# GATv2 softmax stage: additive start mask, masking moved to GpSimd and overlapped, max and exp split in pieces, and an even share of the weighting

A Trainium2 kernel in raw Bass, reviewed for correctness before it was run.

## The reference

~~~python
import numpy as np
import jax
import jax.numpy as jnp
def _softmax(x, axis=-1):
    return jax.nn.softmax(x, axis=axis)
def _gelu(x):
    return jax.nn.gelu(x, approximate=True)
def _silu(x):
    return jax.nn.silu(x)
def _sigmoid(x):
    return jax.nn.sigmoid(x)
def _layernorm(x, axis=-1, eps=1e-05):
    m = jnp.mean(x, axis=axis, keepdims=True)
    v = jnp.var(x, axis=axis, keepdims=True)
    return (x - m) / jnp.sqrt(v + eps)
def _scatter_add(tgt, idx, src, axis=0):
    return tgt.at[idx].add(src)
def _segment_sum(src, seg, n):
    return jax.ops.segment_sum(src, seg, n)
kernel_name = 'mk_gnn_resnorm_d2_gnn_r32_97d25c'
def setup_inputs(seed: int=0):
    np.random.seed(seed)
    _w = jnp.asarray
    def _rec_inputs():
        import jax
        import jax.numpy as jnp
        _gk = jax.random.key(seed)
        x = -0.0002117 + 1 * jax.random.normal(jax.random.fold_in(_gk, 1), (3125, 256), jnp.float32)
        src = jax.random.randint(jax.random.fold_in(_gk, 2), (50000,), 0, 3125, jnp.int32)
        dst = jax.random.randint(jax.random.fold_in(_gk, 3), (50000,), 0, 3125, jnp.int32)
        _o = jnp.argsort(dst, stable=True)
        src = src[_o]
        dst = dst[_o]
        edge_weight = jax.random.uniform(jax.random.fold_in(_gk, 13), (50000,), jnp.float32, 0.0, 1)
        return (x, src, dst, edge_weight)
    x, src, dst, edge_weight = _rec_inputs()
    def _L0_gnn_setup():
        import jax, jax.numpy as jnp
        import numpy as np
        N = 3125
        E = 100000
        F_IN = 256
        F_OUT = 256
        key = jax.random.key(seed)
        k1, k2, k3, k4, k5 = jax.random.split(key, 5)
        x = jax.random.normal(k1, (N, F_IN), dtype=jnp.float32)
        edge_row = jax.random.randint(k2, (E,), 0, N, dtype=jnp.int32)
        edge_col = jax.random.randint(k3, (E,), 0, N, dtype=jnp.int32)
        edge_val = jax.random.uniform(k4, (E,), dtype=jnp.float32)
        W = jax.random.normal(k5, (2 * F_IN, F_OUT), dtype=jnp.float32) * (1.0 / np.sqrt(2 * F_IN))
        b = jnp.zeros((F_OUT,), dtype=jnp.float32)
        return {'x': x, 'edge_row': edge_row, 'edge_col': edge_col, 'edge_val': edge_val, 'W': W, 'b': b}
    _L0_gnn_all = _L0_gnn_setup()
    _L0_gnn_in = {k: v for k, v in _L0_gnn_all.items() if k in ('W', 'b')}
    del _L0_gnn_all
    def _L1_gnn_setup():
        import jax, jax.numpy as jnp
        import numpy as np
        N = 50000
        D = 256
        H = 8
        C = D // H
        E = 12500
        NEG_SLOPE = 0.2
        def _gatv2_layer(x, src, dst, Wl, Wr, att, b):
            n = x.shape[0]
            xl = (x @ Wl).reshape(n, H, C)
            xr = (x @ Wr).reshape(n, H, C)
            e = jax.nn.leaky_relu(xl[src] + xr[dst], NEG_SLOPE)
            score = jnp.einsum('ehc,hc->eh', e, att)
            smax = jax.ops.segment_max(score, dst, num_segments=n)
            ex = jnp.exp(score - smax[dst])
            denom = jax.ops.segment_sum(ex, dst, num_segments=n)
            alpha = ex / jnp.maximum(denom[dst], 1e-16)
            out = jax.ops.segment_sum(alpha[:, :, None] * xl[src], dst, num_segments=n)
            return out.reshape(n, H * C) + b
        key = jax.random.key(seed)
        ks = jax.random.split(key, 12)
        inp = {'edge_index': jax.random.randint(ks[0], (2, E), 0, N, dtype=jnp.int64) if jax.config.jax_enable_x64 else jax.random.randint(ks[0], (2, E), 0, N), 'node_embedding': jax.random.normal(ks[1], (N, D), jnp.float32) * 0.1}
        for i in range(2):
            inp[f'Wl{i}'] = jax.random.normal(ks[2 + 4 * i], (D, D), jnp.float32) / np.sqrt(D).astype(np.float32)
            inp[f'Wr{i}'] = jax.random.normal(ks[3 + 4 * i], (D, D), jnp.float32) / np.sqrt(D).astype(np.float32)
            inp[f'att{i}'] = jax.random.normal(ks[4 + 4 * i], (H, C), jnp.float32) / np.sqrt(C).astype(np.float32)
            inp[f'b{i}'] = jnp.zeros((D,), jnp.float32)
        return inp
    _L1_gnn_all = _L1_gnn_setup()
    _L1_gnn_in = {k: v for k, v in _L1_gnn_all.items() if k in ('Wl0', 'Wr0', 'att0', 'b0', 'Wl1', 'Wr1', 'att1', 'b1')}
    del _L1_gnn_all
    return {'x': x, 'src': src, 'dst': dst, 'edge_weight': edge_weight, 'L0_gnn_W': _L0_gnn_in['W'], 'L0_gnn_b': _L0_gnn_in['b'], 'L1_gnn_Wl0': _L1_gnn_in['Wl0'], 'L1_gnn_Wr0': _L1_gnn_in['Wr0'], 'L1_gnn_att0': _L1_gnn_in['att0'], 'L1_gnn_b0': _L1_gnn_in['b0'], 'L1_gnn_Wl1': _L1_gnn_in['Wl1'], 'L1_gnn_Wr1': _L1_gnn_in['Wr1'], 'L1_gnn_att1': _L1_gnn_in['att1'], 'L1_gnn_b1': _L1_gnn_in['b1']}
def reference(x, src, dst, edge_weight, L0_gnn_W, L0_gnn_b, L1_gnn_Wl0, L1_gnn_Wr0, L1_gnn_att0, L1_gnn_b0, L1_gnn_Wl1, L1_gnn_Wr1, L1_gnn_att1, L1_gnn_b1):
    import jax
    import jax.numpy as jnp
    def _L0_gnn_ref(x, edge_row, edge_col, edge_val, W, b):
        import jax, jax.numpy as jnp
        import numpy as np
        N = 3125
        E = 100000
        F_IN = 256
        F_OUT = 256
        gathered = edge_val[:, None] * x[edge_col]
        support = jax.ops.segment_sum(gathered, edge_row, num_segments=N)
        h = jnp.concatenate([x, support], axis=1)
        out = h @ W + b
        return jax.nn.relu(out)
    def _L1_gnn_ref(edge_index, node_embedding, Wl0, Wr0, att0, b0, Wl1, Wr1, att1, b1):
        import jax, jax.numpy as jnp
        import numpy as np
        N = 50000
        D = 256
        H = 8
        C = D // H
        E = 12500
        NEG_SLOPE = 0.2
        def _gatv2_layer(x, src, dst, Wl, Wr, att, b):
            n = x.shape[0]
            xl = (x @ Wl).reshape(n, H, C)
            xr = (x @ Wr).reshape(n, H, C)
            e = jax.nn.leaky_relu(xl[src] + xr[dst], NEG_SLOPE)
            score = jnp.einsum('ehc,hc->eh', e, att)
            smax = jax.ops.segment_max(score, dst, num_segments=n)
            ex = jnp.exp(score - smax[dst])
            denom = jax.ops.segment_sum(ex, dst, num_segments=n)
            alpha = ex / jnp.maximum(denom[dst], 1e-16)
            out = jax.ops.segment_sum(alpha[:, :, None] * xl[src], dst, num_segments=n)
            return out.reshape(n, H * C) + b
        n = node_embedding.shape[0]
        loops = jnp.arange(n, dtype=edge_index.dtype)
        src = jnp.concatenate([edge_index[0], loops])
        dst = jnp.concatenate([edge_index[1], loops])
        x = node_embedding
        for Wl, Wr, att, b in ((Wl0, Wr0, att0, b0), (Wl1, Wr1, att1, b1)):
            tmp = _gatv2_layer(x, src, dst, Wl, Wr, att, b)
            x = x + jax.nn.gelu(tmp, approximate=False)
        return x
    edge_index = jnp.stack([src, dst])
    x = _layernorm(x + _L0_gnn_ref(x, src, dst, edge_weight, L0_gnn_W, L0_gnn_b), axis=-1)
    x = _layernorm(x + _L1_gnn_ref(edge_index, x, L1_gnn_Wl0, L1_gnn_Wr0, L1_gnn_att0, L1_gnn_b0, L1_gnn_Wl1, L1_gnn_Wr1, L1_gnn_att1, L1_gnn_b1), axis=-1)
    return x
_drawn_inputs = setup_inputs
def setup_inputs(seed=0):
    import zlib
    import numpy as np
    out = dict(_drawn_inputs(seed))
    spreads = {'L0_gnn_b': (0.0, 0.1), 'L1_gnn_b0': (0.0, 0.1), 'L1_gnn_b1': (0.0, 0.304)}
    factors = {}
    for name, (base, spread) in spreads.items():
        noise = np.random.default_rng([zlib.crc32(name.encode()), seed]).standard_normal(out[name].shape)
        drawn = base * np.exp(spread * noise) if base else spread * noise
        out[name] = jnp.asarray(drawn.astype(out[name].dtype))
    for name, factor in factors.items():
        out[name] = (out[name] * factor).astype(out[name].dtype)
    return out
~~~

## The kernel before

This version passed the check below.

Parts that the change does not touch are left out, as marked.

~~~python
import concourse.bass as bass
from concourse import mybir
from contextlib import ExitStack
FP32 = mybir.dt.float32
BF16 = mybir.dt.bfloat16
I32 = mybir.dt.int32
ALU = mybir.AluOpType
ACT = mybir.ActivationFunctionType
AX = mybir.AxisListType.X
P = 128
N, D, H, E = 3125, 256, 8, 50000
C = D // H
NT = -(-N // P)
NP = NT * P
TAIL = N - (NT - 1) * P
NB = -(-E // P)
EB = NB + 1
EP = EB * P
CHUNKS = P // H
NI = -(-(NB + NT - 1) // CHUNKS) * CHUNKS
RUN = NI // CHUNKS
G = 4
NG = NI // G
IR = NI // G
NJ = NT - 1
VS = EB // G + NJ
VD = NG + NJ
XW = D + H
RW = D + 2 * H
UW = D + 1
BIG = 1.0e30
NO_EDGE_DST = float(NP + 800)
NOWHERE = -5000.0
SKIP = 60000.0
PIECES = 5
SLOPE = 0.2
EPS = 1e-5
LAST_EDGES = E - (P - 1) * EB
# ... lines 39 to 47 left out
def build(nc, x, src, dst, edge_weight, W0, b0, gat, out):
    top = ExitStack()
    def sb(name, shape, dt):
        return top.enter_context(nc.sbuf_tensor(name, shape, dt))
    def dram(name, shape, dt):
        return nc.dram_tensor(name, shape, dt)
# ... lines 54 to 61 left out
    def stage():
# ... lines 63 to 70 left out
        def sem(name):
            sems.append(nc.alloc_semaphore(name=f"s{k}_{name}"))
            return sems[-1]
        ps = lambda name, shape: ctx.enter_context(nc.psum_tensor(f"p{k}_{name}", shape, FP32))
        return ctx, sem, ps
    with top:
# ... lines 77 to 95 left out
        X = sb("X", [P, NT * D], FP32)
        Xv = X[:, :].rearrange("p (t d) -> p t d", d=D)
        gath = sb("gath", [P, 4 * G * RW], FP32)
        GATH = gath[:, :].rearrange("p (s g w) -> p s g w", s=4, g=G)
        node = sb("node", [P, 3 * NT * RW // 2], FP32)
        PARTS = node[:, :].bitcast(BF16).rearrange("p (k t w) -> p k t w", k=3, t=NT)
        ACC = node[:, 0:NT * RW].rearrange("p (t w) -> p t w", t=NT)
        SUP = node[:, 0:NT * D].rearrange("p (t d) -> p t d", t=NT)
        DSTM = sb("DSTM", [P, NI], FP32)
        WGT = sb("WGT", [P, NI], FP32)
        RESET = sb("RESET", [P, NI], FP32)
        MASK = sb("MASK", [P, NI], FP32)
        START = sb("START", [P, NI], FP32)
        SRCI = sb("SRCI", [P, NI], I32)
        POSI = sb("POSI", [P, NI], I32)
        JROW = sb("JROW", [1, NI + 2 * P], I32)
        FIRST = sb("FIRST", [P, 2, P], FP32)
        arena = sb("arena", [P, 5 * NI * H + 8], FP32)
        SC = arena[:, 0:NI * H]
        SELF = arena[:, NI * H:2 * NI * H]
        EX = arena[:, 2 * NI * H:4 * NI * H]
        RST = arena[:, 4 * NI * H:5 * NI * H + 1]
        D1 = EX[:, 0:NI * H]
        FW = EX[:, NI * H:2 * NI * H]
        LBC = sb("LBC", [P, 2, G * P], BF16)
        OHT = sb("OHT", [P, 2, G * P], BF16)
        OH = sb("OH", [P, 2, G, P], FP32)
        work = sb("work", [P, 4 * G * XW], FP32)
        Z = work[:, 0:2 * G * XW].rearrange("p (s w) -> p s w", s=2)
        T = work[:, 2 * G * XW:].rearrange("p (s w) -> p s w", s=2)
        GIDX = sb("GIDX", [P, 4, G], I32)
        ctx, sem, ps = stage()
        with ctx:
            M = node[:, 0:NT * EB]
            CUM = arena[:, 0:NT * EB]
# ... lines 131 to 133 left out
            WL = tmp_w[:, 2 * EB:3 * EB]
            SF = tmp_w[:, 3 * EB:4 * EB]
            DF = tmp_w[:, 4 * EB:5 * EB]
            PV = tmp_w[:, 5 * EB:6 * EB]
            BK = tmp_w[:, 6 * EB:7 * EB]
            POS = tmp_w[:, 7 * EB:8 * EB]
            JUNK = tmp_w[:, 8 * EB:9 * EB]
            small = ctx.enter_context(nc.sbuf_tensor("prep_small", [P, 400], FP32))
            PC = small[:, 0:1].bitcast(I32)
            RT = small[:, 8:8 + NT]
            CD = small[:, 40:40 + NT + NJ]
            OFF = small[:, 96:96 + NT]
            BI = small[:, 128:128 + 2 * NJ].bitcast(I32)
            BI2 = small[:, 176:176 + 2 * NJ].bitcast(I32)
            BND = small[:, 224:224 + 2 * NJ]
            VB = small[:, 344:344 + 2 * NJ]
            VBI = small[:, 176:176 + 2 * NJ].bitcast(I32)
            VBJ = small[:, 128:128 + 2 * NJ].bitcast(I32)
            JC = small[:, 280:280 + G + 2]
            JI = small[:, 296:296 + G + 2].bitcast(I32)
            BIX = small[:, 312:312 + G].bitcast(I32)
            BF = small[:, 320:320 + G]
            J128 = small[:, 328:328 + G]
            rows = arena[:, NT * EB:NT * EB + 10 * G * P].rearrange("p (k g q) -> p k g q", k=10, g=G)
            PS, PD, PP, PW, PV2, VAL, ST, RS, MK, LC = [rows[0:IR, k] for k in range(10)]
            LB16 = ctx.enter_context(nc.sbuf_tensor("loc16", [P, G, P], BF16))
            TI = FIRST[:, :, :].rearrange("p k v -> p (k v)").bitcast(I32)
            psum_off = ps("off", [P, 512])
            psum_bnd = ps("bnd", [P, 512])
            psum_tr = [ps(f"tr{k}", [P, 512]) for k in range(4)]
            pad_set, loaded, x_loaded = sem("pad_set"), sem("loaded"), sem("x_loaded")
            consts, chain = sem("consts"), sem("chain")
            edges_ready, edges_stored = sem("edges_ready"), sem("edges_stored")
            counts_ready, sums_ready = sem("counts_ready"), sem("sums_ready")
# ... lines 168 to 170 left out
            with nc.Block() as block:
                @block.sync
                def _(sp):
# ... lines 174 to 183 left out
                    for arr, flat in ((SF, src_d), (DF, dst_d), (PV, prev_d), (WL, w_d)):
                        sp.dma_start(flat[:, :].rearrange("b q -> (b q)").rearrange("(p c) -> p c", c=EB), arr).then_inc(edges_stored, 16)
                    sp.dma_start(sup_d[E:E + P, :], arena[:, 0:UW]).then_inc(edges_stored, 16)
                    sp.dma_start(sup_d[E + P:EP, :], arena[0:EP - E - P, 0:UW]).then_inc(edges_stored, 16)
                    sp.wait_ge(edges_ready, 2)
                    sp.dma_start(pos_d[:, :].rearrange("b q -> (b q)").rearrange("(p c) -> p c", c=EB), POS).then_inc(edges_stored, 16)
# ... lines 190 to 195 left out
                    sp.dma_start(JROW[0:1, :], step_d[:, :]).then_inc(steps_back, 16)
                    sp.dma_start(TI, step_d[:, NI:].broadcast_to([P, 2 * P])).then_inc(steps_back, 16)
                    sp.wait_ge(rows_ready, 1)
                    sp.dma_start(loc_d[:, :].rearrange("(g p) q -> p g q", p=IR), LB16[0:IR, :, :]).then_inc(loc_stored, 16)
                    sp.wait_ge(loc_stored, 16)
                    sp.wait_ge(steps_back, 32)
                @block.gpsimd
                def _(pool):
                    IMP = dict(allow_small_or_imprecise_dtypes=True)
# ... lines 205 to 209 left out
                    pool.iota(iota_p[:, :], pattern=[[0, 1]], base=0, channel_multiplier=1, **IMP).then_inc(consts, 1)
                    pool.iota(step_no[:, :], pattern=[[IR, G]], base=0, channel_multiplier=1, **IMP).then_inc(consts, 1)
                    pool.wait_ge(consts, 7)
                    pool.affine_select(out=ident[:, :], in_=ident[:, :], compare_op=ALU.not_equal, fill=1.0, base=0,
# ... lines 214 to 219 left out
                    for row, flat in ((PS, src_d), (PD, dst_d), (PV2, prev_d), (PW, w_d), (PP, pos_d)):
                        for g in range(G):
                            pool.indirect_dma_start(row[:, g, :], None, flat[:, :],
                                                    bass.IndirectOffsetOnAxis(BIX[0:IR, g:g + 1], 0)).then_inc(rows_in, 16)
                @block.vector
                def _(dve):
# ... lines 226 to 267 left out
                    for g in range(G):
                        link(dve.tensor_scalar(JUNK[:, 0:NJ], BND[:, NJ:2 * NJ], step_no[:, g:g + 1], 0.0,
                                               ALU.is_le, ALU.add, accum_out=JC[:, g:g + 1]))
                    dve.tensor_tensor(BF, step_no[:, :], JC[:, 0:G], ALU.subtract).then_inc(steps_ready, 1)
                    dve.wait_ge(steps_ready, 1)
                    dve.tensor_copy(BIX, BF).then_inc(steps_ready, 1)
# ... lines 274 to 285 left out
                    dve.wait_ge(rows_in, 20 * 16)
                    for g in range(G):
                        ins = dve.tensor_scalar(LC[:, g, :], PD[:, g, :], J128[0:IR, g:g + 1], None, ALU.subtract)
                    link(ins)
                    link(dve.tensor_scalar(VAL, LC, 0.0, None, ALU.is_ge))
                    link(dve.scalar_tensor_tensor(VAL, LC, float(P), VAL, ALU.is_lt, ALU.mult))
                    link(dve.tensor_tensor(ST, PD, PV2, ALU.not_equal))
                    link(dve.tensor_tensor(ST, ST, VAL, ALU.mult))
                    dve.tensor_scalar(RS, ST, -BIG, None, ALU.mult)
                    dve.tensor_scalar(MK, VAL, -1.0, BIG, ALU.add, ALU.mult)
                    dve.scalar_tensor_tensor(PV2, PD, -NOWHERE, VAL, ALU.add, ALU.mult)
                    dve.tensor_scalar(PS, PS, float(NP - 1), None, ALU.min)
                    link(dve.scalar_tensor_tensor(PP, PP, -SKIP, VAL, ALU.add, ALU.mult))
                    dve.tensor_scalar(PP, PP, SKIP, None, ALU.add)
                    link(dve.tensor_scalar(PV2, PV2, NOWHERE, None, ALU.add))
                    dve.tensor_copy(LB16[0:IR, :, :], LC).then_inc(rows_ready, 1)
                    dve.wait_ge(rows_ready, 1)
                    for k, col in enumerate((DSTM, SRCI, POSI, WGT, RESET, MASK, START)):
                        dve.wait_ge(trans, k + 1)
                        dve.tensor_copy(col[:, :], psum_tr[k % 4][:, 0:NI]).then_inc(evac, 1)
                @block.tensor
                def _(pe):
                    pe.wait_ge(counts_ready, 1)
                    pe.matmul(psum_off[:, 0:NT], before[:, :], RT, start=True, stop=False)
                    pe.matmul(psum_off[:, 0:NT], ones[:, :], CD[:, 0:NT], start=False, stop=True)
                    pe.matmul(psum_bnd[:, 0:2 * NJ], ones[:, :], CD[:, 1:1 + 2 * NJ], start=True, stop=True).then_inc(sums_ready, 1)
                    pe.wait_ge(rows_ready, 1)
                    for k, row in enumerate((PV2, PS, PP, PW, RS, MK, ST)):
                        if k >= 4:
                            pe.wait_ge(evac, k - 3)
                        for g in range(G):
                            ins = pe.transpose(psum_tr[k % 4][:, g * IR:(g + 1) * IR], row[:, g, :], ident[0:IR, 0:IR])
                        ins.then_inc(trans, 1)
            with nc.Block() as block:
                scan_tr, scan_ev, ch2 = sem("scan_tr"), sem("scan_ev"), sem("ch2")
                res, high, rest, middle, rest2 = sem("res"), sem("high"), sem("rest"), sem("middle"), sem("rest2")
                RX = arena[:, 0:NI * H].rearrange("p (r k h) -> p r k h", r=RUN, k=CHUNKS)
# ... lines 323 to 336 left out
                def _(dve):
# ... lines 338 to 340 left out
                    link(dve.tensor_scalar(FIRST[:, :, :].rearrange("p k v -> p (k v)"), T[:, 0, 0:2 * P], float(P), None, ALU.mult))
                    dve.tensor_copy(RX, RESET[:, :].rearrange("p (k r) -> p r k", k=CHUNKS).unsqueeze(3).broadcast_to([P, RUN, CHUNKS, H])).then_inc(res, 1)
                    for k in range(PIECES):
                        dve.wait_ge(high, k + 1)
                        dve.tensor_tensor(R1v[:, piece(k)], Xv[:, piece(k)], PARTS[:, 0, piece(k), 0:D], ALU.subtract).then_inc(rest, 1)
                    for b in range(-(-RUN // 4)):
                        n = min(4, RUN - 4 * b) * P
# ... lines 348 to 350 left out
                def _(pool):
                    for k in range(PIECES):
                        pool.wait_ge(middle, k + 1)
                        pool.tensor_tensor(R1v[:, piece(k)], R1v[:, piece(k)], PARTS[:, 1, piece(k), 0:D], ALU.subtract).then_inc(rest2, 1)
                @block.scalar
                def _(act):
# ... lines 357 to 367 left out
        with ctx:
            U = gath[:, 0:4 * G * UW].rearrange("p (s g w) -> p s g w", s=4, g=G)
# ... lines 370 to 375 left out
            with nc.Block() as block:
# ... lines 377 to 381 left out
                def _(sp):
                    def body(it):
                        for s in range(4):
# ... lines 385 to 387 left out
                            sp.dma_start(LBC[:, s % 2, :], loc_d[bass.ds(G * q, G), :].rearrange("g q -> (g q)").rearrange("(a n) -> a n", a=1)
                                         .broadcast_to([P, G * P])).then_inc(loc_in[s % 2], 16)
                    quads(sp, body)
                @block.vector
# ... lines 392 to 446 left out
        with ctx:
            U = gath[:, 0:4 * G * UW].rearrange("p (s g w) -> p s g w", s=4, g=G)
            LS = ctx.enter_context(nc.sbuf_tensor("src_local", [P, 2, G], FP32))
# ... lines 450 to 455 left out
            with nc.Block() as block:
# ... lines 457 to 477 left out
                def _(dve):
                    def hots(v, s, turn, past):
                        dve.wait_ge(rows_in[s], 16 * (turn + 1))
                        if past >= 2:
                            dve.wait_ge(sum_ready, v - 1)
                        dve.tensor_tensor(LS[:, s % 2, :], U[:, s, :, D], FIRST[:, 0, bass.ds(v, 1)].broadcast_to([P, G]), ALU.subtract).then_inc(loc_ready, 1)
                        dve.wait_ge(loc_ready, v + 1)
                        dve.tensor_tensor(OH[:, s % 2], iota_row[:, :].unsqueeze(1).broadcast_to([P, G, P]),
                                          LS[:, s % 2, :].unsqueeze(2).broadcast_to([P, G, P]), ALU.is_equal).then_inc(hot_ready, 1)
                    def add(v, s, past):
                        j = dve.value_load(JROW[0:1, bass.ds(NI + v, 1)], min_val=0, max_val=NJ)
                        dve.wait_ge(sum_ready, v + 1)
                        if past:
                            dve.wait_ge(added, v)
                        dve.tensor_tensor(SUP[:, bass.ds(j, 1), :], SUP[:, bass.ds(j, 1), :], sums[s][:, 0:D].unsqueeze(1), ALU.add).then_inc(added, 1)
                    def one(v, s, turn, past):
                        hots(v, s, turn, past)
# ... lines 495 to 511 left out
        WB = sb("WB", [P, 4 * D], FP32)
        VEC = sb("VEC", [P, 3, D], FP32)
        STATS = sb("STATS", [P, NT, 8], FP32)
        MOM = sb("MOM", [P, NT, 2], FP32)
        RSTD = sb("RSTD", [P, NT, 2], FP32)
# ... lines 517 to 529 left out
        XS = gath[:, 0:8 * D].rearrange("p (s w) -> p s w", s=4)
        XT = gath[:, 8 * D:12 * D].rearrange("p (s w) -> p s w", s=2)
        def layernorm(dve, moments, rooted, chain, count, normed):
            link = Chain(dve, chain, count)
            for t in range(NT):
# ... lines 535 to 547 left out
        with ctx:
# ... lines 549 to 553 left out
            O = work[:, 0:2 * D].rearrange("p (s d) -> p s d", s=2)
# ... lines 555 to 615 left out
        for layer, (Wl, Wr, att, bias) in enumerate(gat):
            ctx, sem, ps = stage()
            with ctx:
# ... lines 619 to 627 left out
                LR = part(0, 8 * RW).rearrange("p (s k w) -> p s k w", s=4, k=2)
                RES = part(8 * RW, 4 * RW).rearrange("p (s w) -> p s w", s=4)
                LIN = part(12 * RW, 2 * D).rearrange("p (k w) -> p k w", k=2)
                ZR = part(12 * RW + 2 * D, 2 * D).rearrange("p (s w) -> p s w", s=2)
                S8 = part(12 * RW + 4 * D, 2 * H).rearrange("p (k w) -> p k w", k=2)
                STEPS = 2
                with nc.Block() as block:
# ... lines 635 to 648 left out
                    def _(pool):
                        def copy(t, s):
                            if past(t, 4):
                                pool.wait_ge(transposed, t - 3)
                            pool.tensor_copy(XS[:, s, 0:D].unsqueeze(1), Xv[:, bass.ds(t, 1), :]).then_inc(copied, 1)
                        def one(t, s, turn):
                            if exists(t, 3):
                                copy(t + 3, (s + 3) % 4)
                            if exists(t, -2):
                                s2 = (s - 2) % 4
                                pool.wait_ge(high, t - 1)
                                pool.tensor_tensor(RES[:, s2, :].unsqueeze(1), LR[:, s2, 1, :].unsqueeze(1), PARTS[:, 0, bass.ds(t - 2, 1), :],
                                                   ALU.subtract).then_inc(rest, 1)
                            if exists(t, -3):
                                s3 = (s - 3) % 4
                                pool.wait_ge(middle, t - 2)
                                pool.tensor_tensor(RES[:, s3, :].unsqueeze(1), RES[:, s3, :].unsqueeze(1), PARTS[:, 1, bass.ds(t - 3, 1), :],
                                                   ALU.subtract).then_inc(rest2, 1)
                        for t in range(3):
                            copy(t, t)
                        lagged(pool, one, 3)
                    @block.scalar
                    def _(act):
# ... lines 672 to 676 left out
                        def one(t, s, turn):
# ... lines 678 to 685 left out
                            if exists(t, -4):
                                act.wait_ge(rest2, t - 3)
                                act.activation(PARTS[:, 2, bass.ds(t - 4, 1), :], RES[:, s, :].unsqueeze(1), ACT.Copy).then_inc(low, 1)
                            if exists(t, -3):
                                act.wait_ge(rest, t - 2)
                                act.activation(PARTS[:, 1, bass.ds(t - 3, 1), :], RES[:, (s - 3) % 4, :].unsqueeze(1), ACT.Copy).then_inc(middle, 1)
                            if exists(t, -2):
                                act.wait_ge(chain, STEPS * t)
                                act.activation(PARTS[:, 0, bass.ds(t - 2, 1), :], LR[:, (s - 2) % 4, 1, :].unsqueeze(1), ACT.Copy).then_inc(high, 1)
                        evacuate(0, 0)
                        lagged(act, one, 4)
# ... lines 697 to 719 left out
                    def _(dve):
                        dve.wait_ge(w_in, 64)
                        dve.tensor_scalar(VEC[:, 1, :], VEC[:, 2, :], SLOPE, None, ALU.mult).then_inc(att_ready, 1)
                        dve.wait_ge(att_ready, 1)
                        dve.tensor_scalar(VEC[:, 2, :], VEC[:, 2, :], 1.0 - SLOPE, None, ALU.mult).then_inc(att_ready, 1)
                        dve.wait_ge(att_ready, 2)
                        def one(t, s, turn):
# ... lines 727 to 745 left out
            with ctx:
# ... lines 747 to 754 left out
                with nc.Block() as block:
# ... lines 756 to 771 left out
                    def _(sp):
# ... lines 773 to 775 left out
                        def body(it):
                            for s in range(4):
# ... lines 778 to 780 left out
                                sp.dma_start(LBC[:, s % 2, :], loc_d[bass.ds(G * q, G), :].rearrange("g q -> (g q)")
                                             .rearrange("(a n) -> a n", a=1).broadcast_to([P, G * P])).then_inc(loc_in[s % 2], 16)
                                if not (it is 0 and s < 2):
                                    ps_, turn = back(it, s, 2, 4)
# ... lines 785 to 806 left out
                    def _(dve):
# ... lines 808 to 820 left out
                        def score(q, s2):
                            dve.wait_ge(relu_ready, 2 * q + 2)
                            TR = Tv[:, s2, :, :, 0:C]
                            dve.tensor_tensor(TR, TR, VEC[:, 2, :].rearrange("p (h c) -> p h c", h=H).unsqueeze(1).broadcast_to([P, G, H, C]),
                                              ALU.mult).then_inc(weighted, 1)
                            dve.wait_ge(weighted, q + 1)
                            dve.tensor_reduce(SC[:, bass.ds(G * H * q, G * H)], T[:, s2, :].rearrange("p (g c) -> p g c", c=C + 1),
# ... lines 828 to 862 left out
                            act.activation(GIDX[:, s, :], SRCI[:, G * s:G * (s + 1)], ACT.Copy).then_inc(idx_ready, 1)
                        body(0)
                        with act.Fori(1, turns - 1) as it:
                            body(it)
                        body(turns - 1, ahead=False)
            ctx, sem, ps = stage()
            with ctx:
                psum_f = [ps(f"f{k}", [P, 512]) for k in range(4)]
                BANKS = -(-RUN // 4)
                W = NI * H
                SM = ctx.enter_context(nc.sbuf_tensor(f"summary{layer}", [P, 8], FP32))
                CR = ctx.enter_context(nc.sbuf_tensor(f"carries{layer}", [P, 2], FP32))
                KH = ctx.enter_context(nc.sbuf_tensor(f"by_head{layer}", [H, 10, CHUNKS], FP32))
                F2 = gath[:, 0:W]
                masked, to_rows, rows_ev, chain, summary, sum_in, carried, back_ready, to_cols, cols_ev, shifted, exped = (
                    sem("masked"), sem("to_rows"), sem("rows_ev"), sem("chain"), sem("summary"), sem("sum_in"), sem("carried"),
                    sem("back_ready"), sem("to_cols"), sem("cols_ev"), sem("shifted"), sem("exped"))
                carry_s = sem("carry_s")
                def krh(a):
                    return a.rearrange("p (k r h) -> p k r h", k=CHUNKS, r=RUN)
                def rkh(a):
                    return a.rearrange("p (r k h) -> p k r h", k=CHUNKS, r=RUN)
                with nc.Block() as block:
                    @block.vector
                    def _(dve):
                        link = Chain(dve, chain)
                        link(dve.tensor_tensor(SC.rearrange("p (i h) -> p i h", h=H), SC.rearrange("p (i h) -> p i h", h=H),
                                               MASK[:, :].unsqueeze(2).broadcast_to([P, NI, H]), ALU.add))
                        link(dve.tensor_tensor(SELF.rearrange("p (i h) -> p i h", h=H), SELF.rearrange("p (i h) -> p i h", h=H),
                                               MASK[:, :].unsqueeze(2).broadcast_to([P, NI, H]), ALU.add))
                        dve.tensor_tensor(rkh(FW), krh(SC), krh(SELF), ALU.max).then_inc(masked, 1)
                        dve.tensor_copy(SM[:, 4:5], RST[:, 0:1])
                        link(dve.tensor_reduce(SM[:, 1:2], RST[:, 0:W], AX, ALU.min))
                        link(dve.tensor_reduce(SM[:, 3:4], RST[:, 1:W], AX, ALU.min))
                        link(dve.memset(KH[:, :, :], -BIG))
                        dve.wait_ge(rows_ev, BANKS)
                        link(dve.tensor_tensor_scan(FW, RST[:, 0:W], D1, -BIG, ALU.add, ALU.max))
                        link(dve.tensor_copy(SM[:, 0:1], FW[:, W - 1:W]))
                        link(dve.tensor_tensor_scan(F2[:, ::-1], RST[:, 1:W + 1][:, ::-1], FW[:, ::-1], -BIG, ALU.add, ALU.max))
                        dve.tensor_copy(SM[:, 2:3], F2[:, 0:1]).then_inc(summary, 1)
                        dve.wait_ge(sum_in, 5 * 16)
                        last, low, first, low1, reset = [KH[:, k, :] for k in range(5)]
                        run, left, right, t0, t1 = [KH[:, k, :] for k in range(5, 10)]
                        K1 = CHUNKS - 1
                        link(dve.tensor_tensor_scan(run, low, last, -BIG, ALU.add, ALU.max))
                        link(dve.tensor_copy(left[:, 1:], run[:, 0:K1]))
                        link(dve.tensor_tensor(t0[:, 0:K1], low1[:, 0:K1], reset[:, 1:], ALU.add))
                        link(dve.tensor_tensor_scan(t1[:, ::-1], t0[:, ::-1], first[:, ::-1], -BIG, ALU.add, ALU.max))
                        link(dve.tensor_tensor(right[:, 0:K1], t1[:, 1:], reset[:, 1:], ALU.add))
                        dve.tensor_copy(t0, right).then_inc(carried, 1)
                        dve.wait_ge(back_ready, 2 * 16)
                        link(dve.tensor_tensor_scan(F2, RST[:, 0:W], D1, CR[:, 0:1], ALU.add, ALU.max))
                        dve.tensor_tensor_scan(D1[:, ::-1], RST[:, 1:W + 1][:, ::-1], F2[:, ::-1], CR[:, 1:2], ALU.add, ALU.max).then_inc(masked, 1)
                        dve.wait_ge(cols_ev, BANKS)
                        dve.tensor_tensor(krh(SC), krh(SC), rkh(FW), ALU.subtract)
                        dve.tensor_tensor(krh(SELF), krh(SELF), rkh(FW), ALU.subtract).then_inc(shifted, 1)
                        dve.wait_ge(exped, 2)
                        EXs = EX.rearrange("p (i w) -> p i w", w=2 * H)[:, :, H:2 * H]
                        dve.tensor_tensor(EXs, EXs, START[:, :].unsqueeze(2).broadcast_to([P, NI, H]), ALU.mult)
                    @block.gpsimd
                    def _(pool):
                        pool.memset(ACC, 0.0)
                    @block.tensor
                    def _(pe):
                        pe.wait_ge(masked, 1)
                        for r in range(RUN):
                            b = r // 4
                            if b >= 4 and r % 4 == 0:
                                pe.wait_ge(rows_ev, b - 3)
                            ins = pe.transpose(psum_f[b % 4][:, (r % 4) * P:(r % 4 + 1) * P], FW[:, r * P:(r + 1) * P], ident[:, :])
                            if r % 4 == 3 or r == RUN - 1:
                                ins.then_inc(to_rows, 1)
                        pe.wait_ge(masked, 2)
                        pe.wait_ge(rows_ev, BANKS)
                        for r in range(RUN):
                            b = r // 4
                            if b >= 4 and r % 4 == 0:
                                pe.wait_ge(cols_ev, b - 3)
                            ins = pe.transpose(psum_f[b % 4][:, (r % 4) * P:(r % 4 + 1) * P], D1[:, r * P:(r + 1) * P], ident[:, :])
                            if r % 4 == 3 or r == RUN - 1:
                                ins.then_inc(to_cols, 1)
                    @block.scalar
                    def _(act):
                        for dst_buf, full, done in ((D1, to_rows, rows_ev), (FW, to_cols, cols_ev)):
                            for b in range(BANKS):
                                n = min(4, RUN - 4 * b) * P
                                act.wait_ge(full, b + 1)
                                act.activation(dst_buf[:, b * 4 * P:b * 4 * P + n], psum_f[b % 4][:, 0:n], ACT.Copy).then_inc(done, 1)
                        EXv = EX.rearrange("p (i w) -> p i w", w=2 * H)
                        act.wait_ge(shifted, 1)
                        act.activation(EXv[:, :, 0:H], SC.rearrange("p (i h) -> p i h", h=H), ACT.Exp).then_inc(exped, 1)
                        act.activation(EXv[:, :, H:2 * H], SELF.rearrange("p (i h) -> p i h", h=H), ACT.Exp).then_inc(exped, 1)
                    @block.sync
                    def _(sp):
                        SLOW = dict(allow_slow_non_contiguous=True)
                        sp.wait_ge(summary, 1)
                        sp.dma_start(sum_d[:, :], SM[:, 0:5]).then_inc(carry_s, 16)
                        sp.wait_ge(carry_s, 16)
                        for k in range(5):
                            sp.dma_start(KH[:, k, :], sum_d[:, k].rearrange("(k h) -> h k", h=H), **SLOW).then_inc(sum_in, 16)
                        sp.wait_ge(carried, 1)
                        for k in range(2):
                            sp.dma_start(carry_d[k, :].rearrange("(k h) -> h k", h=H), KH[:, 6 + k, :], **SLOW).then_inc(carry_s, 16)
                        sp.wait_ge(carry_s, 48)
                        for k in range(2):
                            sp.dma_start(CR[:, k:k + 1], carry_d[k, :].rearrange("(p a) -> p a", a=1), **SLOW).then_inc(back_ready, 16)
                        sp.wait_ge(back_ready, 32)
            ctx, sem, ps = stage()
            with ctx:
                sums = [ps(f"sums{k}", [P, 512]) for k in range(4)]
                rows_in = [sem(f"rows_in{k}") for k in range(4)]
                LS = ctx.enter_context(nc.sbuf_tensor(f"dst_local{layer}", [P, 2, G], FP32))
                LD = ctx.enter_context(nc.sbuf_tensor(f"dst_visit{layer}", [P, 4, G], FP32))
                dst_ready = sem("dst_ready")
                cleared, loc_ready, hot_ready, sum_ready, added, weighted, weighted2, appended = (
                    sem("cleared"), sem("loc_ready"), sem("hot_ready"), sem("sum_ready"), sem("added"), sem("weighted"),
                    sem("weighted2"), sem("appended"))
                turns = VD // 4
                PG = 3
                EXv = EX.rearrange("p (i w) -> p i w", w=2 * H)
                with nc.Block() as block:
                    def quads(eng, body):
                        body(0)
                        with eng.Fori(1, turns) as it:
                            body(it)
                    def visit(eng, v):
                        j = eng.value_load(JROW[0:1, bass.ds(NI + P + v, 1)], min_val=0, max_val=NJ)
                        return j, group_of(v - j, NG - 1)
                    def weigh(eng, s, g0, g1):
                        V = GATH[:, s, g0:g1, 0:D].rearrange("p g (h c) -> p g h c", h=H)
# ... lines 993 to 1004 left out
                    def _(pool):
                        def body(it):
                            for s in range(4):
                                pool.wait_ge(appended, 4 * it + s + 1)
                                weigh(pool, s, 0, PG).then_inc(weighted, 1)
                        quads(pool, body)
                    @block.scalar
                    def _(act):
                        def body(it):
                            for s in range(4):
# ... lines 1015 to 1019 left out
                                act.wait_ge(rows_in[s], 16 * (it + 1))
                                act.activation(GATH[:, s, :, D:RW], EXv[:, bass.ds(G * q, G), :], ACT.Copy).then_inc(appended, 1)
                        quads(act, body)
                    @block.tensor
# ... lines 1024 to 1037 left out
                    def _(dve):
                        def hots(v, s, it, first):
# ... lines 1040 to 1042 left out
                            dve.tensor_tensor(LS[:, s % 2, :], LD[:, s, :], FIRST[:, 1, bass.ds(v, 1)].broadcast_to([P, G]),
                                              ALU.subtract).then_inc(loc_ready, 1)
                            dve.wait_ge(appended, v + 1)
                            weigh(dve, s, PG, G).then_inc(weighted2, 1)
                            dve.wait_ge(loc_ready, v + 1)
                            dve.tensor_tensor(OH[:, s % 2], iota_row[:, :].unsqueeze(1).broadcast_to([P, G, P]),
                                              LS[:, s % 2, :].unsqueeze(2).broadcast_to([P, G, P]), ALU.is_equal).then_inc(hot_ready, 1)
                        def add(v, s, first):
                            j = dve.value_load(JROW[0:1, bass.ds(NI + P + v, 1)], min_val=0, max_val=NJ)
                            dve.wait_ge(sum_ready, v + 1)
                            if not first:
                                dve.wait_ge(added, v)
                            dve.tensor_tensor(ACC[:, bass.ds(j, 1), :], ACC[:, bass.ds(j, 1), :], sums[s][:, 0:RW].unsqueeze(1), ALU.add).then_inc(added, 1)
                        def body(it):
                            for s in range(4):
# ... lines 1058 to 1065 left out
            with ctx:
                XL = EX[:, 0:NT * D].rearrange("p (t d) -> p t d", d=D)
                SW = work[:, 0:NT * H].rearrange("p (t h) -> p t h", h=H)
                DN = work[:, NT * H:2 * NT * H].rearrange("p (t h) -> p t h", h=H)
# ... lines 1070 to 1075 left out
                with nc.Block() as block:
# ... lines 1077 to 1081 left out
                    def _(pool):
                        pool.wait_ge(chain, 2)
                        for k in range(PIECES):
                            pool.wait_ge(rows_in[k], 16)
                            pool.tensor_tensor(split(XL[:, piece(k)]), split(XL[:, piece(k)]), by_head(SW[:, piece(k)]), ALU.mult).then_inc(own_ready, 1)
                        for k in range(PIECES):
                            pool.wait_ge(gelu_ready, k + 1)
                            pool.tensor_tensor(Xv[:, piece(k)], Xv[:, piece(k)], XL[:, piece(k)], ALU.add)
                    @block.vector
                    def _(dve):
# ... lines 1092 to 1097 left out
                        for k in range(PIECES):
                            Y = XL[:, piece(k)]
                            dve.wait_ge(own_ready, k + 1)
                            link(dve.tensor_tensor(Y, Y, ACC[:, piece(k), 0:D], ALU.add))
                            link(dve.tensor_tensor(split(Y), split(Y), by_head(DN[:, piece(k)]), ALU.mult))
                            dve.tensor_tensor(Y, Y, VEC[:, 0, :].unsqueeze(1).broadcast_to([P, NT // PIECES, D]), ALU.add).then_inc(gelu_in, 1)
                    @block.scalar
                    def _(act):
# ... lines 1106 to 1135 left out
_INS = ['x', 'src', 'dst', 'edge_weight', 'L0_gnn_W', 'L0_gnn_b', 'L1_gnn_Wl0', 'L1_gnn_Wr0', 'L1_gnn_att0', 'L1_gnn_b0',
        'L1_gnn_Wl1', 'L1_gnn_Wr1', 'L1_gnn_att1', 'L1_gnn_b1']
def kernel(**inputs):
# ... lines 1139 to 1143 left out
    for name in _INS:
        a = np.ascontiguousarray(inputs[name])
        arrays[f"in_{name}"] = a
        ins.append(nc.dram_tensor(f"in_{name}", a.shape, mybir.dt.from_np(a.dtype), kind="ExternalInput").ap())
    out = nc.dram_tensor("out_0", (N, D), FP32, kind="ExternalOutput").ap()
# ... lines 1149 to 1153 left out
~~~

## The change

The change shortens the segment-softmax stage of each GATv2 layer. It turns `START` into an additive mask (0 at the first edge of a destination, -1e30 elsewhere), so the multiplication after the exponential disappears, and it lets GpSimd add `MASK` and `START` to `SC` and `SELF` while the segmented max runs on other engines. The masked maximum is built in two halves so that the transposes can start after the first, and each `Exp` starts as soon as its own array has been shifted. The weighting in the next stage is shared evenly, with `PG = 2`.

~~~diff
--- before.py
+++ after.py
@@ -153,10 +153,10 @@
             JI = small[:, 296:296 + G + 2].bitcast(I32)
             BIX = small[:, 312:312 + G].bitcast(I32)
             BF = small[:, 320:320 + G]
             J128 = small[:, 328:328 + G]
-            rows = arena[:, NT * EB:NT * EB + 10 * G * P].rearrange("p (k g q) -> p k g q", k=10, g=G)
-            PS, PD, PP, PW, PV2, VAL, ST, RS, MK, LC = [rows[0:IR, k] for k in range(10)]
+            rows = arena[:, NT * EB:NT * EB + 11 * G * P].rearrange("p (k g q) -> p k g q", k=11, g=G)
+            PS, PD, PP, PW, PV2, VAL, ST, RS, MK, LC, NS = [rows[0:IR, k] for k in range(11)]
             LB16 = ctx.enter_context(nc.sbuf_tensor("loc16", [P, G, P], BF16))
             TI = FIRST[:, :, :].rearrange("p k v -> p (k v)").bitcast(I32)
             psum_off = ps("off", [P, 512])
             psum_bnd = ps("bnd", [P, 512])
@@ -291,8 +291,9 @@
                     link(dve.scalar_tensor_tensor(VAL, LC, float(P), VAL, ALU.is_lt, ALU.mult))
                     link(dve.tensor_tensor(ST, PD, PV2, ALU.not_equal))
                     link(dve.tensor_tensor(ST, ST, VAL, ALU.mult))
                     dve.tensor_scalar(RS, ST, -BIG, None, ALU.mult)
+                    dve.tensor_scalar(NS, ST, -1.0, BIG, ALU.add, ALU.mult)
                     dve.tensor_scalar(MK, VAL, -1.0, BIG, ALU.add, ALU.mult)
                     dve.scalar_tensor_tensor(PV2, PD, -NOWHERE, VAL, ALU.add, ALU.mult)
                     dve.tensor_scalar(PS, PS, float(NP - 1), None, ALU.min)
                     link(dve.scalar_tensor_tensor(PP, PP, -SKIP, VAL, ALU.add, ALU.mult))
@@ -309,9 +310,9 @@
                     pe.matmul(psum_off[:, 0:NT], before[:, :], RT, start=True, stop=False)
                     pe.matmul(psum_off[:, 0:NT], ones[:, :], CD[:, 0:NT], start=False, stop=True)
                     pe.matmul(psum_bnd[:, 0:2 * NJ], ones[:, :], CD[:, 1:1 + 2 * NJ], start=True, stop=True).then_inc(sums_ready, 1)
                     pe.wait_ge(rows_ready, 1)
-                    for k, row in enumerate((PV2, PS, PP, PW, RS, MK, ST)):
+                    for k, row in enumerate((PV2, PS, PP, PW, RS, MK, NS)):
                         if k >= 4:
                             pe.wait_ge(evac, k - 3)
                         for g in range(G):
                             ins = pe.transpose(psum_tr[k % 4][:, g * IR:(g + 1) * IR], row[:, g, :], ident[0:IR, 0:IR])
@@ -868,30 +869,33 @@
             ctx, sem, ps = stage()
             with ctx:
                 psum_f = [ps(f"f{k}", [P, 512]) for k in range(4)]
                 BANKS = -(-RUN // 4)
+                HALF = BANKS // 2 * 4
                 W = NI * H
                 SM = ctx.enter_context(nc.sbuf_tensor(f"summary{layer}", [P, 8], FP32))
                 CR = ctx.enter_context(nc.sbuf_tensor(f"carries{layer}", [P, 2], FP32))
                 KH = ctx.enter_context(nc.sbuf_tensor(f"by_head{layer}", [H, 10, CHUNKS], FP32))
                 F2 = gath[:, 0:W]
-                masked, to_rows, rows_ev, chain, summary, sum_in, carried, back_ready, to_cols, cols_ev, shifted, exped = (
+                masked, to_rows, rows_ev, chain, summary, sum_in, carried, back_ready, to_cols, cols_ev, shifted = (
                     sem("masked"), sem("to_rows"), sem("rows_ev"), sem("chain"), sem("summary"), sem("sum_in"), sem("carried"),
-                    sem("back_ready"), sem("to_cols"), sem("cols_ev"), sem("shifted"), sem("exped"))
-                carry_s = sem("carry_s")
+                    sem("back_ready"), sem("to_cols"), sem("cols_ev"), sem("shifted"))
+                carry_s, barred = sem("carry_s"), sem("barred")
                 def krh(a):
                     return a.rearrange("p (k r h) -> p k r h", k=CHUNKS, r=RUN)
+                def krh1(a):
+                    return a.rearrange("p (k r) -> p k r", k=CHUNKS)
                 def rkh(a):
                     return a.rearrange("p (r k h) -> p k r h", k=CHUNKS, r=RUN)
                 with nc.Block() as block:
                     @block.vector
                     def _(dve):
                         link = Chain(dve, chain)
-                        link(dve.tensor_tensor(SC.rearrange("p (i h) -> p i h", h=H), SC.rearrange("p (i h) -> p i h", h=H),
-                                               MASK[:, :].unsqueeze(2).broadcast_to([P, NI, H]), ALU.add))
-                        link(dve.tensor_tensor(SELF.rearrange("p (i h) -> p i h", h=H), SELF.rearrange("p (i h) -> p i h", h=H),
-                                               MASK[:, :].unsqueeze(2).broadcast_to([P, NI, H]), ALU.add))
-                        dve.tensor_tensor(rkh(FW), krh(SC), krh(SELF), ALU.max).then_inc(masked, 1)
+                        for r in (slice(0, HALF), slice(HALF, RUN)):
+                            FWr = rkh(FW)[:, :, r]
+                            link(dve.tensor_tensor(FWr, krh(SC)[:, :, r], krh(SELF)[:, :, r], ALU.max))
+                            dve.tensor_tensor(FWr, FWr, krh1(MASK[:, :])[:, :, r].unsqueeze(3).broadcast_to([P, CHUNKS, FWr.shape[2], H]),
+                                              ALU.add).then_inc(masked, 1)
                         dve.tensor_copy(SM[:, 4:5], RST[:, 0:1])
                         link(dve.tensor_reduce(SM[:, 1:2], RST[:, 0:W], AX, ALU.min))
                         link(dve.tensor_reduce(SM[:, 3:4], RST[:, 1:W], AX, ALU.min))
                         link(dve.memset(KH[:, :, :], -BIG))
@@ -913,27 +917,30 @@
                         dve.wait_ge(back_ready, 2 * 16)
                         link(dve.tensor_tensor_scan(F2, RST[:, 0:W], D1, CR[:, 0:1], ALU.add, ALU.max))
                         dve.tensor_tensor_scan(D1[:, ::-1], RST[:, 1:W + 1][:, ::-1], F2[:, ::-1], CR[:, 1:2], ALU.add, ALU.max).then_inc(masked, 1)
                         dve.wait_ge(cols_ev, BANKS)
-                        dve.tensor_tensor(krh(SC), krh(SC), rkh(FW), ALU.subtract)
-                        dve.tensor_tensor(krh(SELF), krh(SELF), rkh(FW), ALU.subtract).then_inc(shifted, 1)
-                        dve.wait_ge(exped, 2)
-                        EXs = EX.rearrange("p (i w) -> p i w", w=2 * H)[:, :, H:2 * H]
-                        dve.tensor_tensor(EXs, EXs, START[:, :].unsqueeze(2).broadcast_to([P, NI, H]), ALU.mult)
+                        for k, arr in enumerate((SC, SELF)):
+                            dve.wait_ge(barred, k + 1)
+                            dve.tensor_tensor(krh(arr), krh(arr), rkh(FW), ALU.subtract).then_inc(shifted, 1)
                     @block.gpsimd
                     def _(pool):
                         pool.memset(ACC, 0.0)
+                        pool.wait_ge(masked, 2)
+                        for arr, add in ((SC, MASK), (SELF, START)):
+                            arr3 = arr.rearrange("p (i h) -> p i h", h=H)
+                            pool.tensor_tensor(arr3, arr3, add[:, :].unsqueeze(2).broadcast_to([P, NI, H]), ALU.add).then_inc(barred, 1)
                     @block.tensor
                     def _(pe):
-                        pe.wait_ge(masked, 1)
                         for r in range(RUN):
                             b = r // 4
+                            if r in (0, HALF):
+                                pe.wait_ge(masked, 1 + (r > 0))
                             if b >= 4 and r % 4 == 0:
                                 pe.wait_ge(rows_ev, b - 3)
                             ins = pe.transpose(psum_f[b % 4][:, (r % 4) * P:(r % 4 + 1) * P], FW[:, r * P:(r + 1) * P], ident[:, :])
                             if r % 4 == 3 or r == RUN - 1:
                                 ins.then_inc(to_rows, 1)
-                        pe.wait_ge(masked, 2)
+                        pe.wait_ge(masked, 3)
                         pe.wait_ge(rows_ev, BANKS)
                         for r in range(RUN):
                             b = r // 4
                             if b >= 4 and r % 4 == 0:
@@ -948,11 +955,11 @@
                                 n = min(4, RUN - 4 * b) * P
                                 act.wait_ge(full, b + 1)
                                 act.activation(dst_buf[:, b * 4 * P:b * 4 * P + n], psum_f[b % 4][:, 0:n], ACT.Copy).then_inc(done, 1)
                         EXv = EX.rearrange("p (i w) -> p i w", w=2 * H)
-                        act.wait_ge(shifted, 1)
-                        act.activation(EXv[:, :, 0:H], SC.rearrange("p (i h) -> p i h", h=H), ACT.Exp).then_inc(exped, 1)
-                        act.activation(EXv[:, :, H:2 * H], SELF.rearrange("p (i h) -> p i h", h=H), ACT.Exp).then_inc(exped, 1)
+                        for k, arr in enumerate((SC, SELF)):
+                            act.wait_ge(shifted, k + 1)
+                            act.activation(EXv[:, :, k * H:(k + 1) * H], arr.rearrange("p (i h) -> p i h", h=H), ACT.Exp)
                     @block.sync
                     def _(sp):
                         SLOW = dict(allow_slow_non_contiguous=True)
                         sp.wait_ge(summary, 1)
@@ -977,9 +984,9 @@
                 cleared, loc_ready, hot_ready, sum_ready, added, weighted, weighted2, appended = (
                     sem("cleared"), sem("loc_ready"), sem("hot_ready"), sem("sum_ready"), sem("added"), sem("weighted"),
                     sem("weighted2"), sem("appended"))
                 turns = VD // 4
-                PG = 3
+                PG = 2
                 EXv = EX.rearrange("p (i w) -> p i w", w=2 * H)
                 with nc.Block() as block:
                     def quads(eng, body):
                         body(0)
~~~

## The check

The check is the build for the chip, then a run in the instruction-level simulator with its race detector on. The run must end, and the outputs must be finite and agree with the reference within bounds. The ways it can end:

A. it passes
B. a data race: two accesses to the same memory (SBUF, PSUM or DRAM) that nothing orders, a PSUM bank conflict among them
C. a semaphore race: a wait that different increments can meet, or an increment or clear that is not ordered with a wait and can change what the wait sees
D. deadlock or hang: instructions wait on each other for ever, whether the build finds the cycle, the simulator stops, or the run times out
E. NaN or inf turns up in an output or on the way
F. wrong values: finite, but they differ from the reference by more than the check allows
G. a read of memory that was never written or still holds another tile's data, or an access out of bounds
H. the build refuses the kernel: no space, an operand or instruction that the hardware rules do not allow, or a check of the builder such as low-precision accumulation
I. the chip stops the program with an error

## The review, before the run

Sizes: NT=25, EB=392, NI=416, RUN=26, BANKS=7, HALF=12 and W=3328. `arena` holds 16648 words per partition.

**Prep, `NS`.** The eleventh row block ends at 9800 + 11·512 = 15432, inside `arena`. `NS` is written after `link` on `ST`, in the same place as `RS` and `MK`, and PE reads it after `rows_ready`. Its value (ST-1)·1e30 is 0 or -1e30. One use of `START` is visible and it was converted; uses in omitted lines cannot be seen.

**Masked max in halves.** `rkh(FW)[:, :, r]` covers words 0–1535 for r<12 and 1536–3327 for the rest, so PE reading the first half never meets DVE writing the second. The max is linked before the in-place add. All operands have three free dimensions, as those of the older max had. max(SC,SELF)+MASK equals the old max of two masked arrays.

**`masked`.** DVE gives three increments in order: two half-adds, then the backward scan. PE waits for 1 at r=0, 2 at r=12 and 3 before the second transposes. GpSimd waits for 2. HALF=12 falls on a bank boundary, and the `rows_ev`/`cols_ev` bank guards are unchanged.

**`SC` and `SELF` on GpSimd.** Both max reads are complete before the second `masked` increment, so `pool.wait_ge(masked, 2)` covers them. DVE waits for `barred` 1, then 2, before each subtract. This is ordered.

**`FW` overwritten by the forward scan.** `rows_ev` at 7 implies that every transpose of `FW` is done. Safe.

**`EX`, the least trusted place.** `EX` is `arena[:, 2 * NI * H:4 * NI * H]`, and `FW = EX[:, NI * H:2 * NI * H]` is its upper half. `EXv` views all of `EX` as 416 items of 16 words, so `EXv[:, :, 0:H]` writes words 16i..16i+7. For i from 208 to 415 those words lie at 3328 and above, inside `FW`. The `SC` exponential therefore overwrites half the words of `FW`.

In the old code both subtracts were issued before the single `shifted` increment, which the second one carried. ACT's first write to `EX` thus followed the last read of `FW`.

In the new loop the `SC` subtract raises `shifted` to 1. ACT passes `act.wait_ge(shifted, k + 1)` with k=0 and writes `EXv[:, :, 0:H]`. Meanwhile DVE has only `dve.wait_ge(barred, 2)` before the second `tensor_tensor(krh(arr), krh(arr), rkh(FW), ALU.subtract)`, which reads all of `FW`. GpSimd normally finished that add long before.

Nothing orders the ACT write against this DVE read. No semaphore runs from the second subtract to the first exponential, nor from the first exponential to the second subtract.

The overlap in time is real. Both instructions cover 3328 elements per partition. At one element per cycle that is about 3.5 µs on VectorE and 2.8 µs plus a fixed cost on ScalarE, and both become ready when the first subtract ends. The `SELF` subtract can then read exponentials where it expects segment maxima, so values would also be damaged, but the race detector should stop the run first. This happens in layer 0 already.

The second exponential waits for `shifted` 2 and is safe. `D1`, the lower half of `EX`, has no reader left by then, because `cols_ev` at 7 follows all its transposes.

**Numerics apart from that.** -1e30 minus a finite maximum gives exp 0, as the old multiplication by 0 did. Invalid edges also have destination -5000 and match no one-hot column.

**Waits.** Every target is reachable: `barred` 2, `shifted` 2, `masked` 3. No cycle was found.

**`PG = 2`.** GpSimd takes groups 0–1 and DVE takes 2–3; the ranges are disjoint and complete.

Chances: A 3%, B 92%, C 1%, D 1%, E 0.5%, F 1%, G 0.5%, H 1%, I 0%.

Forecast: B

## The result

The version failed with a data race.

~~~text
RaceCondition: Single-core race (core 0)
WRITE(arena) without proper synchronization with prior op READ(arena) which is DVE instruction #1549, but this WRITE is only synchronized with DVE instructions through #1548.
Prior Instruction I-5371 : DVE TensorTensor wait:S[s7_barred]>=2 out=[dt.float32@arena_set+3328:[[16648, 128], [1, 3328]]] in=[dt.float32@arena_set+3328:[[16648, 128], [1, 3328]], dt.float32@arena_set+9984:[[16648, 128], [8, 16], [128, 26], [1, 8]]] op=AluOpType.subtract  update:S[s7_shifted]++1
Current Instruction I-5473 : ACT Activation wait:S[s7_shifted]>=1 out=[dt.float32@arena_set+6656:[[16648, 128], [16, 416], [1, 8]]] in=[dt.float32@arena_set:[[16648, 128], [1, 3328]], 0, 1, 0] func=ActivationFunctionType.Exp 
~~~

## The repair

A later version passed the same check. Against the failing version:

~~~diff
--- before.py
+++ after.py
@@ -950,20 +950,20 @@
                                 ins.then_inc(to_cols, 1)
                     @block.scalar
                     def _(act):
                         for dst_buf, full, done in ((D1, to_rows, rows_ev), (FW, to_cols, cols_ev)):
                             for b in range(BANKS):
                                 n = min(4, RUN - 4 * b) * P
                                 act.wait_ge(full, b + 1)
                                 act.activation(dst_buf[:, b * 4 * P:b * 4 * P + n], psum_f[b % 4][:, 0:n], ACT.Copy).then_inc(done, 1)
                         EXv = EX.rearrange("p (i w) -> p i w", w=2 * H)
+                        act.wait_ge(shifted, 2)
                         for k, arr in enumerate((SC, SELF)):
-                            act.wait_ge(shifted, k + 1)
                             act.activation(EXv[:, :, k * H:(k + 1) * H], arr.rearrange("p (i h) -> p i h", h=H), ACT.Exp)
                     @block.sync
                     def _(sp):
                         SLOW = dict(allow_slow_non_contiguous=True)
                         sp.wait_ge(summary, 1)
                         sp.dma_start(sum_d[:, :], SM[:, 0:5]).then_inc(carry_s, 16)
                         sp.wait_ge(carry_s, 16)
                         for k in range(5):
                             sp.dma_start(KH[:, k, :], sum_d[:, k].rearrange("(k h) -> h k", h=H), **SLOW).then_inc(sum_in, 16)
~~~

## Why

**The fault.** The exponentials write into memory that also holds the operand of the subtracts. `EX = arena[:, 2 * NI * H:4 * NI * H]` starts at word 6656 and spans 6656 words, since NI·H = 3328. `FW = EX[:, NI * H:2 * NI * H]` is its upper half and starts at word 9984. Both subtracts read all of `FW`.

`EXv` views the whole of `EX` as 416 items of 16 words. `EXv[:, :, 0:H]` writes the first 8 words of each item. From item 208 on (16·208 = 3328) those words lie in `FW`, so the very first exponential overwrites half of it.

Before the change this was ordered. Only the second subtract, the one on `SELF`, incremented `shifted`. `act.wait_ge(shifted, 1)` therefore followed the last read of `FW`.

The change gave each subtract its own increment and each exponential its own wait, `act.wait_ge(shifted, k + 1)`. That covers the input each exponential reads (`SC`, then `SELF`), but not the part of `FW` that the first one overwrites.

**How the message comes about.**

1. DVE finishes the subtract on `SC`, and `shifted` becomes 1.
2. DVE goes on to the subtract on `SELF`, behind only `dve.wait_ge(barred, k + 1)` with k = 1. It reads `FW`.
3. ACT passes the wait for 1 and writes `EX`.

The tool shows exactly this pair. The prior instruction is the DVE subtract with `wait:S[s7_barred]>=2`, at offset 3328 (`SELF`), reading offset 9984 (`FW`). The current one is the ACT `Exp` with `wait:S[s7_shifted]>=1`, writing offset 6656 with pattern `[16, 416], [1, 8]`. The phrase "only synchronized with DVE instructions through #1548", while the read is #1549, says that ACT's wait reaches one DVE instruction short.

**The repair.** `act.wait_ge(shifted, 2)` before the loop makes both exponentials wait for both subtracts, and the wait inside the loop goes. DVE gives only two increments of `shifted`, one per subtract, so a value of 2 means that the last read of `FW` is done. This restores the missing order, so it cures the fault and does not merely silence the check.

The price is that the `SC` exponential no longer overlaps the `SELF` subtract. No timing is shown.

Everything else in the change is kept in the later version that passed: the `NS` row, the additive `START`, the two-half maximum, the GpSimd adds with `barred`, the `masked` counts, and `PG = 2`. None of them causes the failure.

The second exponential already waited for 2 and was never part of the race.

**Not settled.** The failing run stopped at the race, so it does not show how far the output would have been off. The stage number in `s7` is not tied here to a layer, because stages in the omitted lines cannot be counted.

## On a chip

It would probably do harm on a chip too, since the Trainium skill's "The Big Picture" says engines run in parallel and order themselves only through semaphores. By the ScalarE and VectorE rates on the skill pages, both passes over 3328 elements take roughly 3 to 3.6 µs from nearly the same moment, and ACT would reach some words of `FW` before DVE reads them, so some `SELF` scores would have an exponential subtracted in place of a maximum. This is reckoned from the code and those rates and was not run on a chip.

## The review in hindsight

The forecast was right, and so was the cause. The step that decided it was to place `FW` inside `EX` by word offsets, and then to ask what the first exponential writes as well as what it reads. "For i from 208 to 415 those words lie at 3328 and above, inside `FW`" is the overlap the tool reports as a write at 6656 against a read at 9984.

The comparison with the old code closed the case. There the single `shifted` increment sat on the second subtract, so the order existed, and moving to one increment per subtract removed it.

The areas the review called safe (the `masked` and `barred` counts, the halves of `FW`, the `NS` row, `PG = 2`) are borne out by the repaired version, which keeps them all and passes. No real flaw shows.

## What to carry to other kernels

When one completion signal is split into one per piece so that a consumer can start earlier, check the consumer's output as well as its input. The old single wait may also have protected a buffer that the consumer overwrites and that later pieces of the producer still read. Work out the overlap of aliased views by word offsets, strided views included, and make the first overwrite wait for the last read.
